# A change to a kernel

A Trainium2 kernel in raw Bass. Each change is traced through the code before it is run; then its result is given, and at the end why.

## The inputs

From the reference program:

~~~python
kernel_name = 'mk_gnn_resnorm_d4_gnn_r8_2c6a7d'
~~~

The reference program's inputs, by name, type and shape:

~~~text
x: float32 [12500, 32]
src: int32 [400000]
dst: int32 [400000]
edge_attr_2: float32 [400000, 2]
edge_attr_3: float32 [400000, 3]
edge_attr_5: float32 [400000, 5]
edge_weight: float32 [400000]
edge_weight1: float32 [400000, 1]
L0_gnn_W: float32 [6, 8, 8]
L1_gnn_weight: float32 [4, 4, 32, 32]
L2_gnn_g: float32 [32, 96]
L2_gnn_mu: float32 [3, 2]
L2_gnn_sigma: float32 [3, 2]
L2_gnn_root: float32 [32, 32]
L2_gnn_bias: float32 [32]
L3_gnn_w1: float32 [1, 64]
L3_gnn_b1: float32 [64]
L3_gnn_w2: float32 [64, 384]
L3_gnn_b2: float32 [384]
~~~

## The kernel

This version passes the check below. Parts that the changes do not touch are left out, as marked.

~~~python
import concourse.bass as bass
from concourse import mybir
from contextlib import ExitStack
import math
F32 = mybir.dt.float32
I32 = mybir.dt.int32
U32 = mybir.dt.uint32
ALU = mybir.AluOpType
ACT = mybir.ActivationFunctionType
AX = mybir.AxisListType
N, E = 12500, 400000
P = 128
TP = E // P
NP, NJ = 125, 100
T = 25
BODY = 5
IT = TP // (T * BODY)
NB, BL = 640, 625
LN_EPS = 1e-5
C3 = 0.5773502588272095
C6 = 0.40824830532073975
QA = 0.3162277638912201
QB = 0.18257418274879456
QC = 0.3651483654975891
PAD = 2000
NT1 = 3250
IT1 = NT1 // (T * BODY)
BF16 = mybir.dt.bfloat16
class Sem:
    def __init__(self, h):
        self.h, self.base, self.inside, self.per = h, 0, 0, {}
class Val:
    def __init__(self, sem, base, const, loop, lag=0):
        self.sem, self.base, self.const, self.loop, self.lag = sem, base, const, loop, lag
    def before(self):
        return Val(self.sem, self.base, self.const, self.loop, self.lag + 1)
    def at(self, loop, i):
        if self.loop is None:
            return self.base + self.const
        per = self.loop.per[self.sem]
        if loop is self.loop:
            return i * per + (self.base + self.const - per * self.lag)
        return self.base + per * (self.loop.n - 1) + self.const
# ... lines 44 to 54 stand in the diff
class Plan:
    def __init__(self):
        self.ops, self.sems, self.loop = [], [], None
    def sem(self, h):
        s = Sem(h)
        self.sems.append(s)
        return s
    def inc(self, s, n):
        if self.loop:
            s.inside += n
            return Val(s, s.base, s.inside, self.loop)
        s.base += n
# ... lines 67 to 73 stand in the diff
    def end(self):
        L, self.loop = self.loop, None
        for s in self.sems:
            if s.inside:
                L.per[s] = s.inside
                s.base += L.n * s.inside
                s.inside = 0
        self.ops.append(L)
    def now_in(self, s):
        return Val(s, s.base, s.inside, self.loop)
    def now(self, s):
        return Val(s, s.base, 0, None)
    def emit(self, name, e):
        def one(o, loop, i):
            eng, fn, waits, sem, n = o
# ... lines 89 to 95 stand in the diff
            if sem and ins is not None:
                ins.then_inc(sem.h, n)
            elif sem:
                e.sem_inc(sem.h, n)
        for o in self.ops:
            if isinstance(o, Loop):
                if any(x[0] == name for x in o.ops):
                    with e.Fori(0, o.n) as i:
                        for x in o.ops:
                            one(x, o, i)
# ... lines 106 to 112 stand in the diff
        def sb(name, shape, dt=F32):
            return ctx.enter_context(nc.sbuf_tensor("s_" + name, shape, dt))
        pl = Plan()
        def sem(name):
            return pl.sem(ctx.enter_context(nc.semaphore("m_" + name)))
        def dram(name, shape, dt=F32):
            return nc.dram_tensor("d_" + name, shape, dt, kind="Internal").ap()
        scan_d = dram("scan", [E, 32])
        T0_d = dram("t0", [N, 128])
        T1_d = dram("t1", [N * 9, 128])
        T2_d = dram("t2", [N, 96])
# ... lines 124 to 129 stand in the diff
        agg = sb("agg", [P, NJ * 32])
        ta = sb("ta", [P, NJ * 32])
        xr = sb("xr", [P, NT1])
        endi = sb("endi", [P, NJ], U32)
        endb = sb("endb", [P, NJ], U32)
        io125 = sb("io125", [P, 125])
        cnt = sb("cnt", [P, NJ])
        rc = sb("rc", [P, NJ])
        mean = sb("mean", [P, NJ])
        var = sb("var", [P, NJ])
        sd = sb("sd", [P, NJ])
        ident = sb("ident", [P, P])
        mfix = sb("mfix", [P, P])
        ones = sb("ones", [P, P])
        fe = sb("fe", [P, 1], U32)
        tails = sb("tails", [P, 32])
        frow = sb("frow", [P, 32])
        cst = sb("cst", [P, 8])
        mug = sb("mug", [P, 6])
        sgg = sb("sgg", [P, 6])
# ... lines 150 to 156 stand in the diff
                self.at = 0
            def __call__(self, n, dt=F32):
                o = self.at
                self.at += n
                assert self.at <= ARENA, self.at
                v = arena[:, o:o + n]
                return v if dt == F32 else v.bitcast(dt)
        psall = ctx.enter_context(nc.psum_tensor("psall", [P, 4096], F32))
# ... lines 165 to 178 stand in the diff
        s_bg = [sem(f"bg{i}") for i in range(3)]
        s_sc = [sem(f"sc{i}") for i in range(2)]
        for eng, s in (("vector", dv), ("scalar", ac), ("tensor", pe), ("gpsimd", po)):
            pl.op(eng, None, sem=s, n=PAD)
        for s in s_row:
            pl.op("sync", None, sem=s, n=16)
        last = {}
        def V(fn, *waits):
            last["v"] = pl.op("vector", fn, [last.get("v"), *waits], dv)
            return last["v"]
        def A(fn, *waits):
            last["a"] = pl.op("scalar", fn, [last.get("a"), *waits], ac)
            return last["a"]
        def M(fn, *waits):
            return pl.op("tensor", fn, waits, pe)
        def G(fn, *waits):
            last["g"] = pl.op("gpsimd", fn, [last.get("g"), *waits], po)
            return last["g"]
        def D(s, fn, *waits, eng="sync"):
            return pl.op(eng, fn, waits, s, 16)
# ... lines 199 to 203 left out
        def barrier():
            vals = [pl.now(s) for s in pl.sems if s.base]
            for eng in ("sync", "scalar", "vector", "tensor", "gpsimd"):
                pl.op(eng, None, vals)
        def bc(ap, dims):
            return ap.to_broadcast(dims)
# ... lines 210 to 214 left out
        cv = Carve()
        dsti = cv(TP, I32)
        dstf = cv(TP)
        q2 = cv(TP)
        v_dst = D(s_ld, lambda e, i: e.dma_start(dsti, dst_v))
        D(s_ix[0], lambda e, i: e.dma_start(xs[0:NP, :], x_v))
# ... lines 221 to 227 stand in the diff
        small(sgg[:, :], SG.rearrange("k d -> (k d)").rearrange("(o c) -> o c", o=1).to_broadcast([P, 6]))
# ... lines 229 to 236 stand in the diff
        G(lambda e, i: e.iota(pidi[:, :], [[0, 1]], base=TP - 1, channel_multiplier=TP))
        G(lambda e, i: e.memset(ones[:, :], 1.0))
        G(lambda e, i: e.memset(ident[:, :], 0.0))
        G(lambda e, i: e.affine_select(out=ident[:, :], in_=ident[:, :], compare_op=ALU.not_equal, fill=1.0,
                                       base=0, pattern=[[-1, P]], channel_multiplier=1))
        tri = sb("tri", [P, P])
        g_c = G(lambda e, i: e.affine_select(out=tri[:, :], in_=ones[:, :], compare_op=ALU.is_gt, fill=0.0,
                                             base=0, pattern=[[1, P]], channel_multiplier=-1))
        V(lambda e, i: e.tensor_copy(dstf, dsti), v_dst)
        memset(mask[:, 0:1], 0.0)
        V(lambda e, i: e.tensor_tensor(mask[:, 1:TP], dstf[:, 1:TP], dstf[:, 0:TP - 1], ALU.is_equal))
        V(lambda e, i: e.tensor_scalar(q2[:, 0:TP], dstf, dstf[:, 0:1], None, ALU.is_equal))
        fef = sb("fef", [P, 1])
        V(lambda e, i: e.tensor_reduce(fef[:, :], q2[:, 0:TP], AX.X, ALU.add))
        pidf = sb("pidf", [P, 1])
# ... lines 252 to 260 stand in the diff
        CEN = [-1.0, -0.333333283662796, 0.3333333730697632, 1.0]
        v = V(lambda e, i: e.tensor_copy(bff[0:1, :], bfi[0:1, :]), l_bf)
        M(lambda e, i: e.matmul(ps[1][0:NP, 0:512], ones[0:1, 0:NP], bff[0:1, 0:512], start=True, stop=True), v)
        m = M(lambda e, i: e.matmul(ps[2][0:NP, 0:128], ones[0:1, 0:NP], bff[0:1, 512:640], start=True, stop=True))
        barrier()
        cv = Carve()
# ... lines 267 to 272 left out
        blk = [cv(BL, I32) for _ in range(6)]
# ... lines 274 to 288 left out
        for j in range(NJ):
            s = j % 3
            sl = j % 6
            got = pl.op("gpsimd", lambda e, i, j=j, sl=sl: e.indirect_dma_start(
# ... lines 293 to 315 left out
        barrier()
        def buckets():
# ... lines 318 to 369 left out
            barrier()
# ... lines 371 to 384 left out
            hv = hb_.rearrange("p (s b) -> p s b", s=5)
# ... lines 386 to 400 left out
            barrier()
# ... lines 402 to 414 left out
            barrier()
# ... lines 416 to 445 left out
            barrier()
# ... lines 447 to 460 left out
            barrier()
        def table(layer):
            cv = Carve()
            if layer == 3:
# ... lines 465 to 473 left out
                barrier()
# ... lines 475 to 504 left out
            S = {0: 512, 1: 4608, 2: 384}[layer]
# ... lines 506 to 510 left out
            for g in range(25):
# ... lines 512 to 523 left out
                if layer == 1:
                    vs = []
                    for q, (b, m) in enumerate(outs):
                        for a3 in range(3):
                            so = st[s][0:NP].rearrange("p (q a b c o) -> p q a b c o", q=4, a=3, b=3, c=2)[:, q, a3]
# ... lines 529 to 561 left out
            barrier()
        def edges(layer):
# ... lines 564 to 569 left out
            AW = {0: 9, 1: 4, 2: 2, 3: 3}[layer]
            np_, tp_ = (NJ, NT1) if layer == 1 else (P, TP)
            msk = xr if layer == 1 else mask
            at = [cv(T * AW) for _ in range(3)]
            si = [cv(32 * (T + 1)) for _ in range(2)]
            so = [cv(32 * (T + 1)) for _ in range(2)]
            mr = [cv(32 * (T + 1)) for _ in range(2)]
            row = [cv(32 * T) for _ in range(2)]
            siv = [a.rearrange("p (f t) -> p f t", f=32) for a in si]
            sov = [a.rearrange("p (f t) -> p f t", f=32) for a in so]
            mrv = [a.rearrange("p (f t) -> p f t", f=32) for a in mr]
            sit = [a[:, :, 1:T + 1].rearrange("p f t -> p t f") for a in siv]
            for a in (0, 1):
# ... lines 583 to 589 stand in the diff
                off[0] += T * n
# ... lines 591 to 607 stand in the diff
                s1x, sn, Q, bm = tmp(5), tmp(3), tmp(9), tmp(1)
            elif layer == 1:
                B, e1, MK, PR, LH, W4, UU = tmp(8), tmp(4), tmp(6), tmp(12), tmp(4), tmp(4), tmp(2)
                OH = [cv(T * NJ) for _ in range(2)]
                MS = [cv(T * 32) for _ in range(2)]
# ... lines 613 to 657 stand in the diff
                def tt(i, k=k):
                    return i * (T * BODY) + k * T
                if layer == 1:
                    vi = va = D(s_at[s], lambda e, i, s=s, tt=tt: e.dma_start(
                        at[s].bitcast(U32), pay_d.rearrange("(p t) c -> p (t c)", p=P)[:, bass.ds(tt(i) * 4, T * 4)]), free(("g", s)))
                else:
                    vi = D(s_ix[s], lambda e, i, s=s, tt=tt: e.dma_start(
                        idx[s].bitcast(I32), src_v[:, bass.ds(tt(i), T)]), free(("g", s)))
                if layer == 0:
                    for o, w_, a_ in ((0, 1, ew1), (1, 3, ea3), (4, 5, ea5)):
                        va = D(s_at[s], lambda e, i, s=s, tt=tt, o=o, w_=w_, a_=a_: e.dma_start(
                            at[s][:, o * T:(o + w_) * T], a_.rearrange("(p t) d -> p (t d)", p=P)[:, bass.ds(tt(i) * w_, T * w_)]),
                            free(("g", s)))
                elif layer == 2:
# ... lines 672 to 682 stand in the diff
                        bass.IndirectOffsetOnAxis(ap=at[s].bitcast(U32)[:, 4 * t:4 * t + 1] if layer == 1 else idx[s][:, t:t + 1], axis=0)),
                        [vi, free(("g", s))] if t == 0 else [], s_g[layer][s], 16)
# ... lines 685 to 696 stand in the diff
                    w7 = work[:, 0:7 * T * 24].rearrange("p (m t c) -> p m t c", m=7, t=T)
                    w4 = work[:, 7 * T * 24:].rearrange("p (t u m) -> p t u m", t=T, u=8)
                    VV(lambda e, i: e.tensor_copy(s1x[:, :, 0:3], a1), va)
                    VV(lambda e, i: e.tensor_copy(s1x[:, :, 3:5], a1[:, :, 0:2]))
                    VV(lambda e, i: e.tensor_scalar(sn, s1x[:, :, 2:5], -1.0, None, ALU.mult))
                    for o0, st_, f in ((2, 4, 0), (1, 2, 1), (5, 2, 3)):
                        VV(lambda e, i, o0=o0, st_=st_, f=f: e.tensor_scalar(
                            Q[:, :, o0:o0 + st_ + 1:st_], a2[:, :, f:f + 1].to_broadcast([P, T, 2]), QA, None, ALU.mult))
                    VV(lambda e, i: e.tensor_scalar(Q[:, :, 4:5], a2[:, :, 2:3], QC, None, ALU.mult))
                    VV(lambda e, i: e.tensor_scalar(bm, a2[:, :, 2:3], -QB, None, ALU.mult))
                    VV(lambda e, i: e.scalar_tensor_tensor(out=Q[:, :, 0:1], in0=a2[:, :, 4:5], scalar=-QA, in1=bm, op0=ALU.mult, op1=ALU.add))
                    VV(lambda e, i: e.scalar_tensor_tensor(out=Q[:, :, 8:9], in0=a2[:, :, 4:5], scalar=QA, in1=bm, op0=ALU.mult, op1=ALU.add))
# ... lines 709 to 726 left out
                elif layer == 1:
# ... lines 728 to 731 left out
                    Mv = MK.rearrange("p t (d k) -> p (t d) k", d=2)
# ... lines 733 to 769 left out
                elif layer == 2:
                    a2 = att.rearrange("p (t d) -> p t d", d=2)
                    DV = DF.rearrange("p t (k d) -> p t k d", k=3)
                    cb = lambda a: a[:, :].unsqueeze(1).to_broadcast([P, T, 6])
                    VV(lambda e, i: e.tensor_tensor(
                        DV, bm2(a2, 3), mug[:, :].rearrange("p (k d) -> p k d", k=3).unsqueeze(1).to_broadcast([P, T, 3, 2]),
                        ALU.subtract), va)
                    VV(lambda e, i: e.tensor_tensor(DF, DF, DF, ALU.mult))
                    VV(lambda e, i: e.tensor_tensor(DF, DF, cb(sgg), ALU.mult))
                    v = VV(lambda e, i: e.tensor_reduce(GS, DV, AX.X, ALU.add))
                    a = AA(lambda e, i: e.activation(GS, GS, ACT.Exp, scale=-0.5), v)
                    wv = work.rearrange("p (q c) -> p q c", c=32)
                    r = VV(lambda e, i: e.tensor_tensor(
                        wv, g0.rearrange("p t (q c) -> p (t q) c", c=32),
                        GS.rearrange("p t (q o) -> p (t q) o", o=1).to_broadcast([P, 3 * T, 32]), ALU.mult), vg, a)
# ... lines 785 to 889 stand in the diff
                    row[s2][0:np_].rearrange("p (t f) -> p t f", t=T), sov[s2][0:np_, :, 1:T + 1].rearrange("p f t -> p t f"), ACT.Copy),
                    vs, prow)
                release(("so", s2), ar_)
                vr = D(s_row[s2], lambda e, i, s2=s2, tt=tt: e.dma_start(
                    scan_d[0:np_ * tp_, :].rearrange("(p t) f -> p (t f)", p=np_)[:, bass.ds(tt(i) * 32, T * 32)], row[s2][0:np_]), ar_, eng="scalar")
                release(("row", s2), vr)
            for k in range(BODY):
                chunk(k)
            pl.end()
            last.clear()
            barrier()
            w = None
            if layer != 1:
# ... lines 903 to 917 left out
            if layer == 2:
                V(lambda e, i: e.tensor_tensor(r3(agg), r3(agg), bj(rc), ALU.mult), w)
                V(lambda e, i: e.tensor_tensor(xs[0:NP, :], agg[0:NP, :], xr[0:NP, 0:NJ * 32], ALU.add))
            else:
                V(lambda e, i: e.tensor_tensor(xs[0:NP, :], xs[0:NP, :], agg[0:NP, :], ALU.add), w)
            V(lambda e, i: e.tensor_reduce(mean[0:NP, :], r3(xs), AX.X, ALU.add))
            V(lambda e, i: e.tensor_scalar(mean[0:NP, :], mean[0:NP, :], 1.0 / 32, None, ALU.mult))
            V(lambda e, i: e.tensor_tensor(r3(xs), r3(xs), bj(mean), ALU.subtract))
            V(lambda e, i: e.tensor_tensor(ta[0:NP, :], xs[0:NP, :], xs[0:NP, :], ALU.mult))
            V(lambda e, i: e.tensor_reduce(var[0:NP, :], r3(ta), AX.X, ALU.add))
            v = V(lambda e, i: e.tensor_scalar(var[0:NP, :], var[0:NP, :], 1.0 / 32, LN_EPS, ALU.mult, ALU.add))
            a = A(lambda e, i: e.activation(sd[0:NP, :], var[0:NP, :], ACT.Sqrt), v)
            V(lambda e, i: e.reciprocal(sd[0:NP, :], sd[0:NP, :]), a)
            v = V(lambda e, i: e.tensor_tensor(r3(xs), r3(xs), bj(sd), ALU.mult))
# ... lines 932 to 938 stand in the diff
            edges(layer)
            if stages == layer:
                break
        blk_ = ctx.enter_context(nc.Block())
        for name in ("sync", "scalar", "vector", "tensor", "gpsimd"):
            def run(e, name=name):
                pl.emit(name, e)
# ... lines 946 to 950 left out
def kernel(**inputs):
# ... lines 952 to 956 left out
    for name in _INS:
        a = _np.ascontiguousarray(inputs[name])
        arrays[f"in_{name}"] = a
        args.append(nc.dram_tensor(f"in_{name}", a.shape, mybir.dt.from_np(a.dtype), kind="ExternalInput").ap())
    args.append(nc.dram_tensor("out_x", (N, 32), F32, kind="ExternalOutput").ap())
# ... lines 962 to 964 left out
~~~

## The check

Each version is built for the chip and then run in the instruction-level simulator with its race detector on. The run must end, and the outputs must be finite and agree with the reference within bounds. A version can fail by a data race, a semaphore race, a deadlock, NaN or inf, wrong values, a read of memory that it has not written, or a refusal by the build. The simulator fills memory that was never written with NaN and refuses most reads of bytes that still belong to an earlier tile. The race detector takes semaphore waits and drains, with what follows from them, as order. Queue order serves between TensorE's matmuls and transposes, except in the row-tile case below; on another engine it does not order a compute instruction's write after an earlier compute instruction's read, whatever the distance. It also counts as data races, when nothing orders them, two engines on one PSUM bank and 32-partition quadrant, reads included; two matmuls from different row tiles of one tiling mode into one bank and quadrant; and two Pool instructions in which different Q7 cores both read or both write the same 16 partitions, the cores being counted from each operand's start partition. A wait on an engine's compute instruction covers its earlier compute instructions. Most reads of SBUF or PSUM bytes last written under another tensor's name are refused, padding included.

## Change 1, to the kernel above

~~~diff
--- before.py
+++ after.py
@@ -44,11 +44,9 @@
 class Late:
     def __init__(self, found, key):
         self.found, self.key = found, key
-    @property
-    def sem(self):
-        return self.found[self.key].sem
-    def at(self, loop, i):
-        return self.found[self.key].before().at(loop, i)
+    def vals(self):
+        got = self.found[self.key]
+        return [v.before() for v in (got if isinstance(got, list) else [got])]
 class Loop:
     def __init__(self, n):
         self.n, self.ops, self.per = n, [], {}
@@ -67,7 +65,14 @@
         return Val(s, s.base, 0, None)
     def op(self, eng, fn, waits=(), sem=None, n=1):
         v = self.inc(sem, n) if sem else None
-        (self.loop.ops if self.loop else self.ops).append((eng, fn, [w for w in waits if w], sem, n))
+        flat, todo = [], list(waits)
+        while todo:
+            w = todo.pop(0)
+            if isinstance(w, (list, tuple)):
+                todo = list(w) + todo
+            elif w:
+                flat.append(w)
+        (self.loop.ops if self.loop else self.ops).append((eng, fn, flat, sem, n))
         return v
     def begin(self, n):
         self.loop = Loop(n)
@@ -89,7 +94,10 @@
             if eng != name:
                 return
             for w in waits:
-                e.wait_ge(w.sem.h, w.at(loop, i))
+                for v in (w.vals() if isinstance(w, Late) else [w]):
+                    e.wait_ge(v.sem.h, v.at(loop, i))
+                    if name == "sync" and loop is not None:
+                        e.sem_inc(self.pool2.h, 1)
             if name == "gpsimd" and loop is not None and waits:
                 e.sem_inc(self.pool.h, 1)
             ins = fn(e, i) if fn else None
@@ -106,7 +114,7 @@
             else:
                 one(o, None, None)
 def gnn_kernel(nc, x, src, dst, ea2, ea3, ea5, ew, ew1, W0, W1, G2, MU, SG, ROOT, BIAS, w1, b1, w2, b2, out,
-               dbg=None, stages=9):
+               begin=0, stages=9):
     ctx = ExitStack()
     with ctx:
         ctx.enter_context(nc.allow_non_contiguous_dma(reason="small strided loads of weights and block heads"))
@@ -124,6 +132,8 @@
         T3_d = dram("t3", [N, 48])
         pay_d = dram("pay", [P * NT1, 4], U32)
         til_d = dram("til", [NT1])
+        ea3_d = dram("ea3", [P, (TP + T) * 3])
+        ew_d = dram("ew", [P, TP + T])
         cle_d = dram("cle", [N + 1])
         mask = sb("mask", [P, TP])
         xs = sb("x", [P, NJ * 32])
@@ -150,7 +160,7 @@
         biasg = sb("biasg", [P, 32])
         wb = sb("wb", [98, 64])
         w2a = sb("w2a", [65, 384])
-        ARENA = 34200
+        ARENA = 34700
         arena = sb("arena", [P, ARENA])
         class Carve:
             def __init__(self):
@@ -165,14 +175,17 @@
         ps = [psall[:, 512 * i:512 * i + 512] for i in range(8)]
         dv, ac, pe, po = sem("dv"), sem("ac"), sem("pe"), sem("po")
         pl.pool = sem("idle")
+        pl.pool2 = sem("idle2")
         s_ld = sem("ld")
         s_ld2 = sem("ld2")
+        s_cp = sem("cp")
         s_fx = sem("fx")
         s_fi = sem("fi")
         s_st = [sem(f"st{i}") for i in range(2)]
         s_ix = [sem(f"ix{i}") for i in range(3)]
         s_at = [sem(f"at{i}") for i in range(3)]
         s_ng = sem("ng")
+        s_dr = [sem(f"dr{i}") for i in range(3)]
         s_row = [sem(f"row{i}") for i in range(2)]
         s_out = sem("out")
         s_g = [[sem(f"g{l}_{i}") for i in range(3)] for l in range(4)]
@@ -221,7 +234,9 @@
         bfi = cv(NB, I32)
         bff = cv(NB)
         l_bf = D(s_ix[1], lambda e, i: e.dma_start(bfi[0:1, :], dst.rearrange("(a b) -> b a", a=NB)[0:1, :]))
-        n_small = 0
+        for d_, s_, w_ in ((ea3_d, ea3.rearrange("(p t) d -> p (t d)", p=P), 3), (ew_d, ew.rearrange("(p t) -> p t", p=P), 1)):
+            D(s_cp, lambda e, i, d_=d_, s_=s_, w_=w_: e.dma_start(d_[:, 0:TP * w_], s_), eng="scalar")
+            D(s_cp, lambda e, i, d_=d_, s_=s_, w_=w_: e.dma_start(d_[:, TP * w_:(TP + T) * w_], s_[:, 0:T * w_]), eng="scalar")
         def small(dst_ap, src_ap):
             D(s_ix[2], lambda e, i: e.dma_start(dst_ap, src_ap), eng="scalar")
         small(mug[:, :], MU.rearrange("k d -> (k d)").rearrange("(o c) -> o c", o=1).to_broadcast([P, 6]))
@@ -229,8 +244,10 @@
         small(biasg[:, :], BIAS.rearrange("(o c) -> o c", o=1).to_broadcast([P, 32]))
         small(wb[96:97, :], w1)
         small(wb[97:98, :], b1.rearrange("(o c) -> o c", o=1))
-        small(w2a[0:64, :], w2)
-        small(w2a[64:65, :], b2.rearrange("(o c) -> o c", o=1))
+        for r_, q_ in ((w2a[0:64, :], w2), (w2a[64:65, :], b2.rearrange("(o c) -> o c", o=1))):
+            small(r_[:, 0:128], q_[:, 0:128])
+            small(r_[:, 128:384].rearrange("p (u m) -> p u m", u=8)[:, :, 0:24], q_[:, 192:384].rearrange("p (u m) -> p u m", u=8))
+            small(r_[:, 128:384].rearrange("p (u m) -> p u m", u=8)[:, :, 24:32], q_[:, 128:192].rearrange("p (u m) -> p u m", u=8))
         nidi = sb("nidi", [P, NJ], I32)
         g_nid = G(lambda e, i: e.iota(nidi[:, :], [[1, NJ]], base=0, channel_multiplier=NJ))
         pidi = sb("pidi", [P, 1], I32)
@@ -252,9 +269,9 @@
         V(lambda e, i: e.tensor_copy(pidf[:, :], pidi[:, :]), g_c)
         V(lambda e, i: e.tensor_scalar(fef[:, :], fef[:, :], float(-TP), pidf[:, :], ALU.add, ALU.add))
         V(lambda e, i: e.tensor_copy(fe[:, :], fef[:, :]))
-        dg = sb("dg", [P, P])
-        v = V(lambda e, i: e.tensor_scalar(dg[:, :], ident[:, :], dstf[:, 0:1], None, ALU.mult))
-        m = M(lambda e, i: e.matmul(ps[0][:, 0:P], ones[:, :], dg[:, :], start=True, stop=True), v)
+        dg = cv(P)
+        v = V(lambda e, i: e.tensor_scalar(dg, ident[:, :], dstf[:, 0:1], None, ALU.mult))
+        m = M(lambda e, i: e.matmul(ps[0][:, 0:P], ones[:, :], dg, start=True, stop=True), v)
         V(lambda e, i: e.tensor_scalar(mfix[:, :], ps[0][:, 0:P], dstf[:, TP - 1:TP], None, ALU.is_equal), m)
         V(lambda e, i: e.tensor_tensor(mfix[:, :], mfix[:, :], tri[:, :], ALU.mult))
         h3 = 2.0 / 3.0
@@ -583,7 +600,7 @@
                 memset(mrv[a][:, :, 0:1], 0.0)
                 memset(so[a], 0.0)
             work = cv({0: 7 * T * 24 + T * 32, 1: T * 128, 2: T * 96, 3: 0}[layer]) if layer < 3 else None
-            sm = cv({0: 600, 1: 1400, 2: 400, 3: 1200}[layer])
+            sm = ta[:, 0:3200] if layer == 3 else cv({0: 600, 1: 1400, 2: 400}[layer])
             off = [0]
             def tmp(n):
                 o = off[0]
@@ -591,17 +608,15 @@
                 assert off[0] <= sm.shape[1], off
                 return sm[:, o:o + T * n].rearrange("p (t c) -> p t c", t=T)
             if layer == 3:
-                HS = [cv(P * T) for _ in range(2)]
+                HS = [cv(P * T), agg[:, :], xr[:, 0:P * T]]
                 dr = [h[96:98] for h in HS]
                 R5 = [cv(5 * 384) for _ in range(2)]
-                Gm = cv(T * 72)
-                M0 = cv(5 * 8 * 16)
-                M1 = cv(5 * 8 * 8)
-                M2 = cv(3 * 5 * 8 * 24)
-                MO = cv(120)
-                S10 = cv(40)
-                pp = cv(T * 24 * 2)
-                for a in (0, 1):
+                Gm = [cv(T * 96) for _ in range(3)]
+                G0 = [cv(T * 16) for _ in range(3)]
+                YS = [cv(T * 20) for _ in range(3)]
+                M2 = [cv(2 * 5 * 8 * 32) for _ in range(2)]
+                M2c = cv(5 * 8 * 32)
+                for a in range(3):
                     memset(dr[a], 1.0)
                     memset(HS[a][64:65], 1.0)
             if layer == 0:
@@ -613,45 +628,117 @@
             elif layer == 2:
                 DF, GS = tmp(6), tmp(3)
             else:
-                Rn, SQ, n2, yP, ys, yc, Q, F0s, Pv, qm = tmp(3), tmp(3), tmp(1), tmp(3), tmp(5), tmp(3), tmp(9), tmp(8), tmp(8), tmp(4)
+                Rn, SQ, n2, qm = tmp(3), tmp(3), tmp(1), tmp(4)
+                o_ = off[0]
+                M0 = sm[:, o_:o_ + 640]
+                pp = sm[:, o_ + 640:o_ + 1840]
             barrier()
             last.clear()
-            pl.begin(IT1 if layer == 1 else IT)
-            used = {}
-            uses = []
-            class Rel:
-                pass
+            def tv(c, o, w_):
+                return c[:, o * T:(o + w_) * T].rearrange("p (t c) -> p t c", t=T)
+            def b3(a, n):
+                return a.unsqueeze(3).to_broadcast([P, a.shape[1], a.shape[2], n])
+            def bm2(a, n):
+                return a.unsqueeze(2).to_broadcast([P, a.shape[1], n, a.shape[2]])
             rel_now, rel_final = {}, {}
             def free(key):
-                if key in rel_now:
-                    return rel_now[key]
-                box = Later(key)
-                return box
-            class Later:
-                def __init__(self, key):
-                    self.key = key
-                def val(self):
-                    return rel_final[self.key].before()
-                @property
-                def sem(self):
-                    return self.val().sem
-                def at(self, loop, i):
-                    return self.val().at(loop, i)
-            def release(key, v):
-                rel_now[key] = v
-                rel_final[key] = v
+                return rel_now.get(key) or Late(rel_final, key)
+            def release(key, *v):
+                rel_now[key] = rel_final[key] = list(v)
             def VV(fn, *w):
-                last["v"] = pl.op("vector", fn, [last.get("v") or Later("lastv"), *w], dv)
-                rel_final["lastv"] = last["v"]
+                last["v"] = pl.op("vector", fn, [last.get("v") or Late(rel_final, "lastv"), *w], dv)
+                rel_final["lastv"] = [last["v"]]
                 return last["v"]
             def AA(fn, *w):
-                last["a"] = pl.op("scalar", fn, [last.get("a") or Later("lasta"), *w], ac)
-                rel_final["lasta"] = last["a"]
+                last["a"] = pl.op("scalar", fn, [last.get("a") or Late(rel_final, "lasta"), *w], ac)
+                rel_final["lasta"] = [last["a"]]
                 return last["a"]
-            gi = 0
-            hb = 0
+            def GG(fn, *w):
+                last["g"] = pl.op("gpsimd", fn, [last.get("g") or Late(rel_final, "lastg"), *w], po)
+                rel_final["lastg"] = [last["g"]]
+                return last["g"]
+            if layer == 3:
+                Y0 = 0.5 / math.sqrt(math.pi)
+                c1 = math.sqrt(3.0 / (4.0 * math.pi))
+                c2a = 0.5 * math.sqrt(15.0 / math.pi)
+                c2b = 0.25 * math.sqrt(5.0 / math.pi)
+                c2c = 0.25 * math.sqrt(15.0 / math.pi)
+                N0 = math.sqrt(4.0 * math.pi) / math.sqrt(16.0)
+                N1 = math.sqrt(4.0 * math.pi) * math.sqrt(3.0) / math.sqrt(32.0)
+                ahead = {}
+            def ysl(sl):
+                y = YS[sl].rearrange("p (t c) -> p t c", t=T)
+                return y[:, :, 0:3], y[:, :, 3:8], y[:, :, 8:11], y[:, :, 11:20]
+            def slot3(kk):
+                return (kk % BODY) % 3
+            def loads3(kk, first=False):
+                sl = slot3(kk)
+                off_ = (lambda i: 0) if first else (lambda i: i * (T * BODY) + kk * T)
+                w_ = [] if first else [free(("y", sl)), free(("H1", sl))]
+                ahead["at"] = D(s_at[sl], lambda e, i: e.dma_start(
+                    at[sl], ea3_d[:, bass.ds(off_(i) * 3, T * 3)]), *w_)
+                ahead["dr"] = D(s_dr[sl], lambda e, i: e.dma_start(
+                    dr[sl][0:1].rearrange("o (p t) -> o p t", p=P),
+                    ew_d.rearrange("(o p) t -> o p t", o=1)[:, :, bass.ds(off_(i), T)]), *w_)
+            def Y3(kk):
+                sl = slot3(kk)
+                yP, ys, yc, Q = ysl(sl)
+                a3 = at[sl].rearrange("p (t d) -> p t d", d=3)
+                w_ = free(("yfree", sl)) if pl.loop else None
+                VV(lambda e, i: e.tensor_tensor(SQ, a3, a3, ALU.mult), ahead["at"])
+                v = VV(lambda e, i: e.tensor_reduce(n2, SQ, AX.X, ALU.add))
+                a = AA(lambda e, i: e.activation(n2, n2, ACT.Sqrt), v)
+                VV(lambda e, i: e.reciprocal(n2, n2), a)
+                v = VV(lambda e, i: e.tensor_tensor(Rn, a3, n2.to_broadcast([P, T, 3]), ALU.mult), free("ya") if pl.loop else None)
+                first = True
+                for o_, k_ in ((yP, N0 * C3 * c1), (yc, N1 * C3 * c1), (ys, N1 * C6 * c1)):
+                    AA(lambda e, i, o_=o_, k_=k_: e.activation(o_[:, :, 0:2], Rn[:, :, 1:3], ACT.Copy, scale=k_), v, w_)
+                    AA(lambda e, i, o_=o_, k_=k_: e.activation(o_[:, :, 2:3], Rn[:, :, 0:1], ACT.Copy, scale=k_))
+                ya = AA(lambda e, i: e.activation(ys[:, :, 3:5], Rn[:, :, 1:3], ACT.Copy, scale=N1 * C6 * c1))
+                release("ya", ya)
+                X_, Y_, Z_ = (Rn[:, :, c:c + 1].to_broadcast([P, T, 2]) for c in range(3))
+                kq = N1 * QA * c2a
+                for f, g_, o0, st_ in ((X_, Y_, 2, 4), (Y_, Z_, 1, 2), (X_, Z_, 5, 2)):
+                    VV(lambda e, i, f=f, g_=g_, o0=o0, st_=st_: e.scalar_tensor_tensor(
+                        out=Q[:, :, o0:o0 + st_ + 1:st_], in0=f, scalar=kq, in1=g_, op0=ALU.mult, op1=ALU.mult), w_)
+                VV(lambda e, i: e.tensor_tensor(qm[:, :, 0:3], Rn, Rn, ALU.mult))
+                VV(lambda e, i: e.tensor_scalar(qm[:, :, 2:3], qm[:, :, 2:3], 3.0, -1.0, ALU.mult, ALU.add))
+                VV(lambda e, i: e.tensor_scalar(Q[:, :, 4:5], qm[:, :, 2:3], N1 * QC * c2b, None, ALU.mult))
+                VV(lambda e, i: e.tensor_scalar(qm[:, :, 2:3], qm[:, :, 2:3], -N1 * QB * c2b, None, ALU.mult))
+                VV(lambda e, i: e.tensor_tensor(qm[:, :, 3:4], qm[:, :, 0:1], qm[:, :, 1:2], ALU.subtract))
+                kd = N1 * QA * c2c
+                VV(lambda e, i: e.scalar_tensor_tensor(out=Q[:, :, 0:1], in0=qm[:, :, 3:4], scalar=-kd, in1=qm[:, :, 2:3], op0=ALU.mult, op1=ALU.add))
+                v = VV(lambda e, i: e.scalar_tensor_tensor(out=Q[:, :, 8:9], in0=qm[:, :, 3:4], scalar=kd, in1=qm[:, :, 2:3], op0=ALU.mult, op1=ALU.add))
+                release(("y", sl), v, ya)
+            def H3(kk):
+                nonlocal hb
+                sl = slot3(kk)
+                HP = P * T
+                for o in range(0, HP, 512):
+                    w_ = min(512, HP - o)
+                    b = 4 + hb % 2
+                    hb += 1
+                    m = M(lambda e, i, b=b, o=o, w_=w_: e.matmul(
+                        ps[b][0:64, 0:w_], wb[96:98, :], dr[sl][:, o:o + w_], start=True, stop=True),
+                        ahead["dr"], rel_now.get(("hp", b)) or (free(("hp", b)) if pl.loop else None))
+                    a = AA(lambda e, i, b=b, o=o, w_=w_: e.activation(
+                        HS[sl][0:64, o:o + w_], ps[b][0:64, 0:w_], ACT.Relu), m, free(("H", sl)) if pl.loop else None)
+                    release(("hp", b), a)
+                release(("H1", sl), m)
+                release(("h", sl), a)
+            gi = hb = tn = 0
+            if layer == 3:
+                last["v"] = last["a"] = pl.now(dv)
+                loads3(0, True)
+                Y3(0)
+                H3(0)
+                barrier()
+                rel_now.clear()
+                last.clear()
+            pl.begin(IT1 if layer == 1 else IT)
             def chunk(k):
-                nonlocal gi, hb
+                nonlocal gi, tn
+                a = aO = None
                 s, s2 = k % 3, k % 2
                 g0 = gb[s].rearrange("p (t c) -> p t c", t=T)
                 att = at[s]
@@ -672,11 +759,7 @@
                     va = D(s_at[s], lambda e, i, s=s, tt=tt: e.dma_start(
                         at[s], ea2.rearrange("(p t) d -> p (t d)", p=P)[:, bass.ds(tt(i) * 2, T * 2)]), free(("g", s)))
                 elif layer == 3:
-                    va = D(s_at[s], lambda e, i, s=s, tt=tt: e.dma_start(
-                        at[s], ea3.rearrange("(p t) d -> p (t d)", p=P)[:, bass.ds(tt(i) * 3, T * 3)]), free(("g", s)))
-                    vd = D(s_st[s2], lambda e, i, s2=s2, tt=tt: e.dma_start(
-                        dr[s2][0:1].rearrange("o (p t) -> o p t", p=P),
-                        ew.rearrange("(o p t) -> o p t", o=1, p=P)[:, :, bass.ds(tt(i), T)]), free(("dr", s2)))
+                    loads3(k + 1)
                 for t in range(T):
                     vg = pl.op("gpsimd", lambda e, i, s=s, t=t: e.indirect_dma_start(
                         gb[s][:, t * CW:(t + 1) * CW], None, tab,
@@ -685,12 +768,6 @@
                 am = AA(lambda e, i, s2=s2, tt=tt: e.activation(
                     mrv[s2][:, :, 1:T + 1], msk[:, bass.ds(tt(i), T)].unsqueeze(1).to_broadcast([P, 32, T]), ACT.Copy),
                     free(("scan", s2)))
-                def tv(c, o, w_):
-                    return c[:, o * T:(o + w_) * T].rearrange("p (t c) -> p t c", t=T)
-                def b3(a, n):
-                    return a.unsqueeze(3).to_broadcast([P, a.shape[1], a.shape[2], n])
-                def bm2(a, n):
-                    return a.unsqueeze(2).to_broadcast([P, a.shape[1], n, a.shape[2]])
                 S = sit[s2]
                 if layer == 0:
                     a0, a1, a2 = tv(att, 0, 1), tv(att, 1, 3), tv(att, 4, 5)
@@ -785,105 +862,92 @@
                     release(("g", s), r)
                     VV(lambda e, i, S=S: e.tensor_reduce(S, work.rearrange("p (t q c) -> p t c q", t=T, q=3), AX.X, ALU.add))
                 else:
-                    Y0 = 0.5 / math.sqrt(math.pi)
-                    c1 = math.sqrt(3.0 / (4.0 * math.pi))
-                    c2a = 0.5 * math.sqrt(15.0 / math.pi)
-                    c2b = 0.25 * math.sqrt(5.0 / math.pi)
-                    c2c = 0.25 * math.sqrt(15.0 / math.pi)
-                    N0 = math.sqrt(4.0 * math.pi) / math.sqrt(16.0)
-                    N1 = math.sqrt(4.0 * math.pi) * math.sqrt(3.0) / math.sqrt(32.0)
-                    a3 = att.rearrange("p (t d) -> p t d", d=3)
-                    VV(lambda e, i: e.tensor_tensor(SQ, a3, a3, ALU.mult), va)
-                    v = VV(lambda e, i: e.tensor_reduce(n2, SQ, AX.X, ALU.add))
-                    a = AA(lambda e, i: e.activation(n2, n2, ACT.Sqrt), v)
-                    VV(lambda e, i: e.reciprocal(n2, n2), a)
-                    VV(lambda e, i: e.tensor_tensor(Rn, a3, n2.to_broadcast([P, T, 3]), ALU.mult))
-                    for o_, k_, n_ in ((yP, N0 * C3 * c1, 3), (yc, N1 * C3 * c1, 3), (ys, N1 * C6 * c1, 3)):
-                        VV(lambda e, i, o_=o_, k_=k_: e.tensor_scalar(o_[:, :, 0:2], Rn[:, :, 1:3], k_, None, ALU.mult))
-                        VV(lambda e, i, o_=o_, k_=k_: e.tensor_scalar(o_[:, :, 2:3], Rn[:, :, 0:1], k_, None, ALU.mult))
-                    VV(lambda e, i: e.tensor_copy(ys[:, :, 3:5], ys[:, :, 0:2]))
-                    X_, Y_, Z_ = (Rn[:, :, c:c + 1] for c in range(3))
-                    kq = N1 * QA * c2a
-                    for f, g_, h_, o0, st_ in ((X_, Y_, 0, 2, 4), (Y_, Z_, 1, 1, 2), (X_, Z_, 2, 5, 2)):
-                        VV(lambda e, i, f=f, g_=g_: e.scalar_tensor_tensor(out=qm[:, :, 0:1], in0=f, scalar=kq, in1=g_, op0=ALU.mult, op1=ALU.mult))
-                        VV(lambda e, i, o0=o0, st_=st_: e.tensor_copy(Q[:, :, o0:o0 + st_ + 1:st_], qm[:, :, 0:1].to_broadcast([P, T, 2])))
-                    VV(lambda e, i: e.tensor_tensor(qm[:, :, 0:3], Rn, Rn, ALU.mult))
-                    VV(lambda e, i: e.tensor_scalar(qm[:, :, 2:3], qm[:, :, 2:3], 3.0, -1.0, ALU.mult, ALU.add))
-                    VV(lambda e, i: e.tensor_scalar(Q[:, :, 4:5], qm[:, :, 2:3], N1 * QC * c2b, None, ALU.mult))
-                    VV(lambda e, i: e.tensor_scalar(qm[:, :, 2:3], qm[:, :, 2:3], -N1 * QB * c2b, None, ALU.mult))
-                    VV(lambda e, i: e.tensor_tensor(qm[:, :, 3:4], qm[:, :, 0:1], qm[:, :, 1:2], ALU.subtract))
-                    kd = N1 * QA * c2c
-                    VV(lambda e, i: e.scalar_tensor_tensor(out=Q[:, :, 0:1], in0=qm[:, :, 3:4], scalar=-kd, in1=qm[:, :, 2:3], op0=ALU.mult, op1=ALU.add))
-                    VV(lambda e, i: e.scalar_tensor_tensor(out=Q[:, :, 8:9], in0=qm[:, :, 3:4], scalar=kd, in1=qm[:, :, 2:3], op0=ALU.mult, op1=ALU.add))
+                    sl = k % 3
+                    Gv = Gm[sl].rearrange("p (t o m) -> p t o m", t=T, o=3)
+                    Gt = [Gv[:, :, :, 0:24].rearrange("p t o (v k) -> p t v o k", k=3)[:, :, :, :, kk] for kk in range(3)]
+                    yP, ys, yc, yQ = ysl(sl)
+                    G0v = G0[sl].rearrange("p (t c) -> p t c", t=T)
                     FX = g0[:, :, 8:48].rearrange("p t (v c) -> p t v c", c=5)
                     F0 = g0[:, :, 0:8]
                     p1 = pp[:, 0:T * 24].rearrange("p (t v c) -> p t v c", t=T, v=8)
                     p2 = pp[:, T * 24:].rearrange("p (t v c) -> p t v c", t=T, v=8)
-                    Gt = Gm.rearrange("p (t o v k) -> p t v o k", t=T, o=3, v=8)
-                    VV(lambda e, i: e.tensor_scalar(Gt[:, :, :, :, 0], FX[:, :, :, 0:3], N1 * C3 * Y0, None, ALU.mult), vg)
-                    VV(lambda e, i: e.tensor_scalar(F0s, F0, N0 * Y0, None, ALU.mult))
-                    VV(lambda e, i: e.tensor_tensor(p1, FX[:, :, :, 2:5], bm2(ys[:, :, 1:4], 8), ALU.mult))
-                    VV(lambda e, i: e.tensor_tensor(p2, FX[:, :, :, 1:4], bm2(ys[:, :, 2:5], 8), ALU.mult))
-                    VV(lambda e, i: e.tensor_tensor(Gt[:, :, :, :, 1], p1, p2, ALU.subtract))
-                    VV(lambda e, i: e.tensor_tensor(p1, FX[:, :, :, 0:1].to_broadcast([P, T, 8, 3]), bm2(Q[:, :, 0:3], 8), ALU.mult))
-                    VV(lambda e, i: e.tensor_tensor(p2, FX[:, :, :, 1:2].to_broadcast([P, T, 8, 3]), bm2(Q[:, :, 3:6], 8), ALU.mult))
-                    VV(lambda e, i: e.tensor_tensor(p1, p1, p2, ALU.add))
-                    VV(lambda e, i: e.tensor_tensor(p2, FX[:, :, :, 2:3].to_broadcast([P, T, 8, 3]), bm2(Q[:, :, 6:9], 8), ALU.mult))
-                    VV(lambda e, i: e.tensor_tensor(Gt[:, :, :, :, 2], p1, p2, ALU.add))
-                    VV(lambda e, i: e.tensor_tensor(p1, FX[:, :, :, 0:3], bm2(yP, 8), ALU.mult))
-                    VV(lambda e, i: e.tensor_reduce(Pv, p1, AX.X, ALU.add))
-                    HP = P * T
-                    for o in range(0, HP, 512):
-                        w_ = min(512, HP - o)
-                        b = 5 + hb % 2
-                        hb += 1
-                        m = M(lambda e, i, b=b, o=o, w_=w_, s2=s2: e.matmul(
-                            ps[b][0:64, 0:w_], wb[96:98, :], dr[s2][:, o:o + w_], start=True, stop=True),
-                            vd, free(("hp", b)))
-                        a = AA(lambda e, i, b=b, o=o, w_=w_, s2=s2: e.activation(
-                            HS[s2][0:64, o:o + w_], ps[b][0:64, 0:w_], ACT.Relu), m, free(("H", s2)))
-                        release(("hp", b), a)
-                    release(("dr", s2), m)
-                    hv = HS[s2][0:65].rearrange("h (p t) -> h p t", p=P)
+                    yv = rel_now.get(("y", sl)) or Late(rel_final, ("y", sl))
+                    AA(lambda e, i: e.activation(Gt[0], FX[:, :, :, 0:3], ACT.Copy, scale=N1 * C3 * Y0), vg, free(("G", sl)))
+                    ag = AA(lambda e, i: e.activation(G0v[:, :, 0:8], F0, ACT.Copy, scale=N0 * Y0))
+                    GG(lambda e, i: e.tensor_tensor(p1, FX[:, :, :, 2:5], bm2(ys[:, :, 1:4], 8), ALU.mult), vg, yv, free(("G", sl)))
+                    GG(lambda e, i: e.tensor_tensor(p2, FX[:, :, :, 1:4], bm2(ys[:, :, 2:5], 8), ALU.mult))
+                    GG(lambda e, i: e.tensor_tensor(Gt[1], p1, p2, ALU.subtract))
+                    GG(lambda e, i: e.tensor_tensor(p1, FX[:, :, :, 0:1].to_broadcast([P, T, 8, 3]), bm2(yQ[:, :, 0:3], 8), ALU.mult))
+                    GG(lambda e, i: e.tensor_tensor(p2, FX[:, :, :, 1:2].to_broadcast([P, T, 8, 3]), bm2(yQ[:, :, 3:6], 8), ALU.mult))
+                    GG(lambda e, i: e.tensor_tensor(p1, p1, p2, ALU.add))
+                    GG(lambda e, i: e.tensor_tensor(p2, FX[:, :, :, 2:3].to_broadcast([P, T, 8, 3]), bm2(yQ[:, :, 6:9], 8), ALU.mult))
+                    GG(lambda e, i: e.tensor_tensor(Gt[2], p1, p2, ALU.add))
+                    GG(lambda e, i: e.tensor_tensor(Gv[:, :, :, 24:32], bm2(F0, 3), b3(yc, 8), ALU.mult))
+                    GG(lambda e, i: e.tensor_tensor(p1, FX[:, :, :, 0:3], bm2(yP, 8), ALU.mult))
+                    GG(lambda e, i: e.tensor_tensor(p2[:, :, :, 0], p1[:, :, :, 0], p1[:, :, :, 1], ALU.add))
+                    gg = GG(lambda e, i: e.tensor_tensor(G0v[:, :, 8:16], p2[:, :, :, 0], p1[:, :, :, 2], ALU.add))
+                    release(("g", s), gg, ag)
+                    release(("yfree", sl), gg)
+                    hv = HS[sl][0:65].rearrange("h (p t) -> h p t", p=P)
+                    hr = rel_now.get(("h", sl)) or Late(rel_final, ("h", sl))
+                    red = None
+                    M0v = M0.rearrange("p (t u m) -> p t u m", t=5, u=8)
+                    M2cv = M2c.rearrange("p (t u m) -> p t u m", t=5, u=8)
+                    def reduce_on_pe(g5, rs, r):
+                        Mv = M2[rs].rearrange("p (q m) -> p q m", m=32)
+                        for mm in range(32):
+                            m = M(lambda e, i, mm=mm: e.matmul(ps[6 + rs][:, 0:80], ident[:, :], Mv[:, :, mm],
+                                                               start=mm == 0, stop=mm == 31),
+                                  [r, free(("po", rs))] if mm == 0 else None)
+                        release(("M2", rs), m)
+                        ts_ = slice(g5 * 5, g5 * 5 + 5)
+                        for o2 in range(2):
+                            a_ = AA(lambda e, i, o2=o2: e.activation(
+                                S[:, ts_, 8 + o2:32:3], ps[6 + rs][:, 40 * o2:40 * o2 + 40]
+                                .rearrange("p (t u) -> p t u", t=5), ACT.Copy), m, free(("scan", s2)))
+                        release(("po", rs), a_)
+                        return a_
                     for g5 in range(5):
                         rs = gi % 2
                         gi += 1
                         for t5 in range(5):
                             t = g5 * 5 + t5
-                            m = M(lambda e, i, t=t, t5=t5, hv=hv: e.matmul(
-                                ps[t5][:, 0:384], hv[:, :, t], w2a[:, :], start=True, stop=True), a, free(("rp", t5)))
-                            ar = AA(lambda e, i, t5=t5, rs=rs: e.activation(
-                                R5[rs][:, t5 * 384:(t5 + 1) * 384], ps[t5][:, 0:384], ACT.Copy), m, free(("R5", rs)))
-                            release(("rp", t5), ar)
+                            b = tn % 4
+                            tn += 1
+                            m = M(lambda e, i, t=t, b=b, hv=hv: e.matmul(
+                                ps[b][:, 0:384], hv[:, :, t], w2a[:, :], start=True, stop=True), hr, free(("rp", b)))
+                            ar = AA(lambda e, i, t5=t5, rs=rs, b=b: e.activation(
+                                R5[rs][:, t5 * 384:(t5 + 1) * 384], ps[b][:, 0:384], ACT.Copy), m, free(("R5", rs)))
+                            release(("rp", b), ar)
+                        if g5 == 4:
+                            release(("H", sl), m)
+                        if red:
+                            reduce_on_pe(*red)
                         Rv = R5[rs].rearrange("p (t c) -> p t c", t=5)
                         ts_ = slice(g5 * 5, g5 * 5 + 5)
                         R8 = lambda o, Rv=Rv: Rv[:, :, o:o + 64].rearrange("p t (u v) -> p t u v", u=8)
-                        M0v = M0.rearrange("p (t u m) -> p t u m", t=5, u=8)
-                        M1v = M1.rearrange("p (t u m) -> p t u m", t=5, u=8)
-                        M2v = M2.rearrange("p (o t u m) -> p o t u m", o=3, t=5, u=8)
-                        MOv = MO.rearrange("p (o t u) -> p o t u", o=3, t=5)
-                        S1v = S10.rearrange("p (t u) -> p t u", t=5)
-                        GO = Gm.rearrange("p (t o m) -> p t o m", t=T, o=3)
-                        VV(lambda e, i, R8=R8, ts_=ts_: e.tensor_tensor(M0v[:, :, :, 0:8], R8(0), bm2(F0s[:, ts_], 8), ALU.mult), ar)
-                        VV(lambda e, i, R8=R8, ts_=ts_: e.tensor_tensor(M0v[:, :, :, 8:16], R8(64), bm2(Pv[:, ts_], 8), ALU.mult))
-                        VV(lambda e, i, R8=R8, ts_=ts_, F0=F0: e.tensor_tensor(M1v, R8(128), bm2(F0[:, ts_], 8), ALU.mult))
-                        R11 = Rv[:, :, 192:384].rearrange("p t (u m) -> p t u m", u=8)
-                        for o in range(3):
-                            r = VV(lambda e, i, o=o, ts_=ts_, R11=R11: e.tensor_tensor(M2v[:, o], R11, bm2(GO[:, ts_, o], 8), ALU.mult))
+                        M2v = M2[rs].rearrange("p (o t u m) -> p o t u m", o=2, t=5, u=8)
+                        R11 = Rv[:, :, 128:384].rearrange("p t (u m) -> p t u m", u=8)
+                        for o in range(2):
+                            r = VV(lambda e, i, o=o, ts_=ts_, R11=R11, M2v=M2v: e.tensor_tensor(
+                                M2v[:, o], R11, bm2(Gv[:, ts_, o], 8), ALU.mult), ar, gg, ag, free(("M2", rs)))
+                        red = (g5, rs, r)
+                        VV(lambda e, i, R8=R8, ts_=ts_: e.tensor_tensor(M0v[:, :, :, 0:8], R8(0), bm2(G0v[:, ts_, 0:8], 8), ALU.mult))
+                        VV(lambda e, i, R8=R8, ts_=ts_: e.tensor_tensor(M0v[:, :, :, 8:16], R8(64), bm2(G0v[:, ts_, 8:16], 8), ALU.mult))
+                        r = VV(lambda e, i, ts_=ts_, R11=R11: e.tensor_tensor(M2cv, R11, bm2(Gv[:, ts_, 2], 8), ALU.mult))
                         release(("R5", rs), r)
                         VV(lambda e, i, ts_=ts_, S=S: e.tensor_reduce(S[:, ts_, 0:8], M0v, AX.X, ALU.add))
-                        VV(lambda e, i: e.tensor_reduce(S1v, M1v, AX.X, ALU.add))
-                        VV(lambda e, i: e.tensor_reduce(MO, M2.rearrange("p (q m) -> p q m", m=24), AX.X, ALU.add))
-                        tq = M1[:, 0:120].rearrange("p (t u o) -> p t u o", t=5, u=8)
-                        VV(lambda e, i, ts_=ts_: e.tensor_tensor(tq, S1v.unsqueeze(3).to_broadcast([P, 5, 8, 3]), bm2(yc[:, ts_], 8), ALU.mult))
-                        VV(lambda e, i, ts_=ts_, S=S: e.tensor_tensor(
-                            S[:, ts_, 8:32].rearrange("p t (u o) -> p t u o", o=3), tq, MOv.rearrange("p o t u -> p t u o"), ALU.add))
-                    release(("g", s), last["v"])
-                    release(("H", s2), m)
+                        VV(lambda e, i, ts_=ts_, S=S: e.tensor_reduce(S[:, ts_, 10:32:3], M2cv, AX.X, ALU.add))
+                        if g5 == 1:
+                            Y3(k + 1)
+                        if g5 == 2:
+                            H3(k + 1)
+                    release(("G", sl), last["v"])
+                    aO = reduce_on_pe(*red)
                 prev = sov[(k - 1) % 2] if k else sov[(BODY - 1) % 2]
                 VV(lambda e, i, s2=s2, prev=prev: e.tensor_copy(siv[s2][0:np_, :, 0:1], prev[0:np_, :, T:T + 1]))
                 vs = VV(lambda e, i, s2=s2: e.tensor_tensor_scan(so[s2][0:np_], mr[s2][0:np_], si[s2][0:np_], 0.0, ALU.mult, ALU.add),
-                        am, free(("so", s2)), a if layer == 1 else None)
+                        am, free(("so", s2)), {1: a, 3: aO}.get(layer))
                 release(("scan", s2), vs)
                 prow = D_prev = free(("row", s2))
                 ar_ = AA(lambda e, i, s2=s2: e.activation(
@@ -932,7 +996,7 @@
             if layer == 3 or stages == layer:
                 D(s_out, lambda e, i: e.dma_start(out.rearrange("(p j) f -> p (j f)", p=NP), xs[0:NP, :]), v)
             barrier()
-        for layer in range(4):
+        for layer in range(begin, 4):
             if layer == 1:
                 buckets()
             table(layer)
~~~

### Trace

1. The hunks in order.
   - `Late.vals` returns a list of lagged values, `Plan.op` flattens nested waits, and `one` adds a `pool2` increment after each sync wait in a loop.
   - `begin` replaces `dbg`. DRAM copies `ea3_d` [P,(TP+T)*3] and `ew_d` [P,TP+T] are added. ARENA grows from 34200 to 34700.
   - Semaphores `idle2`, `cp` and `dr0..2` are added. `w2a` is loaded with its columns permuted. `dg` moves into the arena.
   - Layer 3: `sm` lives in `ta`, `HS` is arena, `agg` and `xr`, and `Gm`, `G0`, `YS` have three slots. `M2` has two slots, with `M2c` beside it.
   - `loads3`, `Y3` and `H3` run one chunk ahead, with a prologue. Pool builds G, and PE sums M2 into banks 6 and 7. H3 uses banks 4/5, and R uses banks 0..3.

2. Wait plumbing. Does an empty or None wait break `op`? Lists are expanded, None is dropped, and a `Val` or `Late` is truthy. `Late.vals` lags every entry. At i=0 a lagged value is `base + const - per`, at most `base`, and the barrier before the loop has already reached it. It must not be negative: PE per body is 5*(7+25+160)=960, below PAD 2000.

   Each `Late` key needs a release inside the loop: in layer 3, "lastv", "lasta", "lastg", "ya", y, yfree, H1, H, h, hp, rp, R5, M2, po, G, g, scan, so and row all get one. Prologue entries in `rel_final` are overwritten before emission.

3. Copies. Row p of `ea3_d` gets 9375 words plus the first 75 again. All four DMAs count on `s_cp`, which only barriers read, at the full 64. The last lookahead load is i=24, kk=5: offset 3000+125=3125, ending at 3150=TP+T. That is in bounds and written, and repeated real data gives no zero norm.

4. `w2a` columns. The destination 128:384 is 8 rows of 32, with 24 from source 192:384 and 8 from 128:192. 8*24+8*8=256, so every column is written in rows 0..63 and in row 64. G has (v k) in 0:24 and F0*yc in 24:32, so one product over 32 gives the old MO plus S1*yc. The order matches.

5. Space. Printed tensors: mask, x, agg, ta and xr are 63900 B. The small ones are endi, endb, io125 and five [P,NJ] (3300), ident, mfix and ones (1536), and biasg, wb and w2a (1920). Then come nidi, pidi, tri, fef and pidf (924) and the rest (340), for 8020. The arena is 138800. The sum is 210720, against about 208 KiB, leaving about 2,100 B. Allocations on hidden lines are not visible, so this stays a small risk.

   Arena in layer 3: gb 3600 if CW is 48, idx 75, at 225, scan buffers 4992, row 1600, HS 3200. R5 is 3840, Gm 7200, G0 1200, YS 1500, M2 5120 and M2c 1280. The total is 33832, under 34700. In `ta`: 11*25=275, then 640 and 1200, ending at 2115 of 3200.

6. Do `agg`, `xr` and `ta` hold live data in layer 3? Layer 2 uses `xr` as its residual. Layer 3 takes the branch adding `xs` and `agg`, and `agg` is filled after the loop barrier on lines left out. `xr` is the mask only in layer 1. Row 64 and rows 96:98 are memset before a barrier, and rows 0:64 are written by the Relu. No unwritten or foreign name is read.

7. Lookahead slots are 0,1,2,0,1, then 0 for kk=5.
   - Chunk 0 loads slot 1, waiting on the lagged Y3(4) and H3(4), the last readers of `at[1]` and `dr[1]`.
   - Chunk 2 loads slot 0, waiting on the lagged kk=5 releases.
   - Chunk 3 loads slot 1 after chunk 0's Y3(1).
   - Chunk 4 loads slot 0 after chunk 2's Y3(3).

   HS writes wait on `("H", sl)`: chunk 0 on chunk 4 of the previous body, chunk 2 on chunk 0, chunk 4 on chunk 3. Chunk 0 reads slot 0 under `("h",0)` lagged, which is chunk 4's H3(5), or the prologue barrier at i=0. Each `s_at` and `s_dr` load follows a consumer of the earlier one, so their counts do not mix.

8. Parities. A body has 25 groups, so group 24 uses rs 0 and the next body starts with rs 0. The lagged release of R5[0], M2[0] and po[0] is exactly group 24's. `tn` runs 125, ends on bank 0 and restarts on bank 0. `hb` runs from 7 to 41, ends on bank 5 and restarts on bank 5. The keys are per bank, so odd counts do no harm.

9. Does ACT race with Vector or Pool? Rn is rewritten only after `free("ya")`. n2's Sqrt is awaited by the reciprocal. YS writes by both engines wait on `("yfree", sl)`, the last Pool reader. Pool waits on both entries of `yv`. G writes wait on `("G", sl)`, the last vector op three uses back. Vector readers wait on `gg` and `ag`. `gb` is released by both `gg` and `ag`. p1 and p2 are Pool-only, chained on `po`, and each operand starts at partition 0, so no Q7 core crosses.

10. PE sum. Matmul mm=0 waits for the second M2 product and for the bank; 32 matmuls run consecutively, start on the first only, into columns 0:80. The Trainium skill's PSUM page says `first_mm` clears the whole bank's bits; no other group is open in banks 6 or 7. M2[rs] is rewritten after the reduction of group g-2, traced in group g-1. ACT writes f=8,11..29 and 9,12..30, while Vector writes 0..7 and 10..31 step 3: disjoint. The scan waits on `aO`.

11. Bank collisions. R and H banks pass from PE to ACT by semaphore. H3's row tile 96 writes banks 4 and 5 only, while the full tiles use 0..3, 6 and 7. The row-tile rule of the Trainium skill's PSUM page is not touched.

12. Closures and legality. `Y3`, `loads3`, `H3` and `reduce_on_pe` hold their own locals, loop variables are bound as defaults, and `chunk` gets a new scope per k. Pool operands are all SBUF, fp32, with three free dims. Vector inputs all start in quadrant 0. `nonlocal hb` binds to the later assignment in `edges`.

13. Deadlock. Each unlagged wait names an op traced earlier, so the order is acyclic. Within group 3, ACT needs R5 from group 1, whose products need reductions already queued on PE. The PE semaphore gains 24000 in layer 3's loop; whether that meets a counter ceiling stays open.

14. Weighing. No unordered access or wrong index turned up. The riskiest new access is H3(5) writing slot 0 for the next body, closed by `free(("H", sl))` and the lagged `("h", sl)`. What remains is the SBUF margin, the PE count and hidden uses of `xr` or `hb`. The forecast is a pass.

Verdict before the run: it passes the check (chance of passing: 77 in 100).

### Result

The version passed the check.

## Why change 1 passed

A near version failed with a data race:

~~~text
PsumBankConflict: PSUM bank conflict (core 0): Activation READ(psall) and the earlier PE WRITE(psall) both use PSUM bank 6, partitions 0-31, and nothing orders them: the earlier instruction is PE instruction #7444 and engine Activation is only synchronized with PE instructions through #7435.
Prior Instruction I-17899 :  PE Matmult out=[dt.float32@psall_set+3328:[[4096, 128], [1, 80]]] in=[dt.float32@s_arena_set+29995:[[34700, 128], [32, 80]], dt.float32@s_ident_set:[[128, 128], [1, 128]]] start_tensor_calc=False stop_tensor_calc=False tile_size=(128, 128) tile_position=(0, 0)  update:S[m_pe]++1
[cut]
~~~

From that version to this one (the hunks that bear on the fault; 4 others are left out):

~~~diff
--- before.py
+++ after.py
@@ -714,5 +717,5 @@
                 for o in range(0, HP, 512):
                     w_ = min(512, HP - o)
-                    b = 5 + 2 * (hb % 2)
+                    b = 4 + hb % 2
                     hb += 1
                     m = M(lambda e, i, b=b, o=o, w_=w_: e.matmul(
@@ -894,5 +897,5 @@
                         Mv = M2[rs].rearrange("p (q m) -> p q m", m=32)
                         for mm in range(32):
-                            m = M(lambda e, i, mm=mm: e.matmul(ps[6][:, 256 * rs:256 * rs + 80], ident[:, :], Mv[:, :, mm],
+                            m = M(lambda e, i, mm=mm: e.matmul(ps[6 + rs][:, 0:80], ident[:, :], Mv[:, :, mm],
                                                                start=mm == 0, stop=mm == 31),
                                   [r, free(("po", rs))] if mm == 0 else None)
@@ -901,5 +904,5 @@
                         for o2 in range(2):
                             a_ = AA(lambda e, i, o2=o2: e.activation(
-                                S[:, ts_, 8 + o2:32:3], ps[6][:, 256 * rs + 40 * o2:256 * rs + 40 * o2 + 40]
+                                S[:, ts_, 8 + o2:32:3], ps[6 + rs][:, 40 * o2:40 * o2 + 40]
                                 .rearrange("p (t u) -> p t u", t=5), ACT.Copy), m, free(("scan", s2)))
                         release(("po", rs), a_)
@@ -910,9 +913,11 @@
                         for t5 in range(5):
                             t = g5 * 5 + t5
-                            m = M(lambda e, i, t=t, t5=t5, hv=hv: e.matmul(
-                                ps[t5][:, 0:384], hv[:, :, t], w2a[:, :], start=True, stop=True), hr, free(("rp", t5)))
-                            ar = AA(lambda e, i, t5=t5, rs=rs: e.activation(
-                                R5[rs][:, t5 * 384:(t5 + 1) * 384], ps[t5][:, 0:384], ACT.Copy), m, free(("R5", rs)))
-                            release(("rp", t5), ar)
+                            b = tn % 4
+                            tn += 1
+                            m = M(lambda e, i, t=t, b=b, hv=hv: e.matmul(
+                                ps[b][:, 0:384], hv[:, :, t], w2a[:, :], start=True, stop=True), hr, free(("rp", b)))
+                            ar = AA(lambda e, i, t5=t5, rs=rs, b=b: e.activation(
+                                R5[rs][:, t5 * 384:(t5 + 1) * 384], ps[b][:, 0:384], ACT.Copy), m, free(("R5", rs)))
+                            release(("rp", b), ar)
                         if g5 == 4:
                             release(("H", sl), m)
~~~

The easiest place to break is the hand-over of the PE reduction to ACT, which is double-buffered by `rs`. `reduce_on_pe` makes its first matmul wait on `free(("po", rs))`, which is the ACT copies of the last group with the same `rs`. The other slot's copies may therefore still be reading.

In the near version both slots lay in `ps[6][:, 256 * rs:256 * rs + 80]`. The message shows PE writing psall+3328 = 6*512+256, so `rs` is 1. Its input at arena 29995 is M2[1], which starts at 29992, plus 3, so `mm` is 3. The counts fit an ACT read of slot 0, synchronized through that reduction's last matmul #7435. Five R matmuls follow, then mm 0 to 3 of the next reduction, ending at #7444. The message does not print the read's columns, so that half is likely.

The message gives the rule and the PSUM skill page agrees: two engines on one bank and quadrant need an order, even at disjoint columns. Here `ps[6 + rs][:, 0:80]` gives each key its own bank. Bank 7 is free because H3 now takes `4 + hb % 2` instead of 5 and 7. Bank 4 is free because R takes `tn % 4`.

The trace in hindsight. The forecast was right. Steps 8, 10 and 11 decided it: keys per bank, banks 6 and 7 for the sums, 4 and 5 for H3, 0 to 3 for R.

Three steps have false words. Step 9: "the last vector op three uses back". With slots 0,1,2,0,1 the previous use of a slot is two, three or five chunks back; the key still names it. Step 12: "with three free dims". The last two Pool adds, on `p2[:, :, :, 0]`, have two. Step 10: "traced in group g-1". The reduction of a chunk's last group is traced at the end of that chunk, before the next group begins; it still precedes the rewrite of its slot.

Step 6 rests on left-out lines for filling `agg`. Step 5 left hidden allocations open; the pass settles that the kernel fits. It also settles for the simulator the PE count of 24000 and the hidden uses of `xr` and `hb`. On a chip: not run.

To carry over. To be checked when a PSUM result is double-buffered between PE and ACT with one release key per slot: that each slot has its own bank or its own 32-partition quadrants, not only its own columns, unless the slots' accesses are ordered against each other too, and that other users have left them or are ordered against the slot's.
